# A change to a kernel

A Trainium2 kernel in raw Bass. Each change is traced through the code before it is run; then its result is given, and at the end why.

## The inputs

The reference program's inputs, by name, type and shape:

~~~text
L0_attn_x: float32 [2, 1024, 128]
L0_attn_W_kv_down: float32 [128, 128]
L0_attn_W_k_up: float32 [128, 128]
L0_attn_W_v_up: float32 [128, 128]
L0_attn_W_q: float32 [128, 128]
L0_attn_W_q_rope: float32 [128, 32]
L0_attn_W_k_rope: float32 [128, 32]
L0_attn_W_o: float32 [128, 128]
L0_ffn_Wg: float32 [8, 128]
L0_ffn_W1: float32 [8, 256, 128]
L0_ffn_b1: float32 [8, 256]
L0_ffn_W2: float32 [8, 256, 128]
L0_ffn_b2: float32 [8, 256]
L0_ffn_W3: float32 [8, 128, 256]
L0_ffn_b3: float32 [8, 128]
~~~

## The kernel

This version passes the check below. Parts that the changes do not touch are left out, as marked.

~~~python
from contextlib import ExitStack
import numpy as np
import concourse.bass as bass
from concourse import mybir
F32 = mybir.dt.float32
F16 = mybir.dt.float16
BF16 = mybir.dt.bfloat16
I32 = mybir.dt.int32
U32 = mybir.dt.uint32
ALU = mybir.AluOpType
ACT = mybir.ActivationFunctionType
AX = mybir.AxisListType
PART = 128
BANK = 512
B, T, D = 2, 1024, 128
NH, HD, DR = 16, 8, 32
E, FF = 8, 256
TOK = B * T
NT = TOK // PART
NC = TOK // BANK
TPC = BANK // PART
FJ = FF // PART
G4 = 4
GPB = NH // G4
NG = B * GPB
KT = T // PART
CPB = T // BANK
EPS = 1e-5
KAPPA = 2.0 ** 15
QK_SCALE = 2.0 ** 8
EXP_SCALE = np.float32(1.0) / np.sqrt(np.float32(HD + DR)) / np.float32(QK_SCALE)
NEG = -1e30
HROW, RROW = 3 * HD, 3 * DR
QK_ROWS = HROW + RROW
ALL_ROWS = QK_ROWS + 2
PACK = {}
# ... lines 37 to 41 left out
PACK_COLS = _at
QLO, KHI, QHI, KLO = range(4)
TOPK = 2
SLOT = 2 * PART
SH = SLOT // PART
SLOTS = 2 * -(-(TOK * TOPK // SLOT + E - 1) // 2)
TAB = SLOTS + 2
assert TAB <= 32 and TOK == E * SLOT
XIN = 4
YIN = 16
def columns(g):
    out = []
    for c in range(CPB):
        for kt in range(TPC * (c + 1)):
            out.append((c, kt, max(0, kt * PART - c * BANK), kt >= c * TPC))
    return out
NCOL = len(columns(0))
MID = GPB * NCOL
SCATTER0 = 8
XT0 = 34
def spread(start):
    out, m, n = {}, 0, start
    while m < TOPK * NT:
        k = 2 if start < MID or not columns(0)[n % NCOL][3] else 1
        out[n] = list(range(m, min(m + k, TOPK * NT)))
        m += k
        n += 1
    return out
SCATTERS, GATHERS = spread(SCATTER0), spread(MID)
SCATTERED = max(SCATTERS) + 1
def max_items(g, c):
    if c:
        return [("max1", g, j, i) for j in range(G4) for i in range(KT - 1, TPC - 1, -1)]
    return [("max2", g, j, i) for j in range(0, G4, 2) for i in range(TPC)]
NMAX = sum(len(max_items(0, c)) for c in range(CPB))
# ... lines 77 to 119 left out
def build(nc, x, wpack, w12, w3, b3, rope, kappa, out):
# ... lines 121 to 124 left out
    qkbuf = nc.dram_tensor("qkbuf", [B, NH, HD, 4 * T], F16).ap()
    maxbuf = nc.dram_tensor("maxbuf", [NG, CPB, 2, G4, BANK], F16).ap()
    xbuf = nc.dram_tensor("xbuf", [SLOTS * SLOT, 2 * D], F16).ap()
    ybuf = nc.dram_tensor("ybuf", [SLOTS * SLOT, D], F32).ap()
    with ExitStack() as ctx:
        def sb(name, shape, dt, scope=ctx):
            return scope.enter_context(nc.sbuf_tensor(name, shape, dt))
        def sem(name):
            return ctx.enter_context(nc.semaphore(name))
        acc = sb("acc", [PART, NT, D], F32)
# ... lines 135 to 137 left out
        identh = sb("identh", [PART, PART], F16)
        identb = sb("identb", [PART, PART], BF16)
        causal = sb("causal", [PART, PART], BF16)
        before = sb("before", [PART, PART], F16)
# ... lines 142 to 144 left out
        rope_s = sb("rope_s", [PART, TOK], F16)
# ... lines 146 to 165 left out
        amax = sb("amax", [PART, 8], F32)
        amax_all = sb("amax_all", [PART, 8], F32)
        pow2 = sb("pow2", [PART, 8], F32)
        ipow = sb("ipow", [PART, 8], F32)
        scales = sb("scales", [PART, 10], F32)
        ALPHA, BETA, TMP, A1, IA1, A2, IA2, TMP2 = (scales[:, i:i + 1] for i in range(8))
        b2_s = sb("b2_s", [PART, E * FJ], F32)
        logit = sb("logit", [PART, NT, E], F32)
        top = sb("top", [PART, NT, 8], F32)
        topi = sb("topi", [PART, NT, 8], U32)
        topf = sb("topf", [PART, NT, 8], F32)
        rw = sb("rw", [PART, 4, NT], F32)
# ... lines 178 to 195 left out
            x_rows = sb("x_rows", [PART, NT, 2 * D], F16, scope)
        xs = sb("xs", [PART, SLOTS, 2 * SLOT], F16)
        ys = xs[:, :, :].bitcast(F32)
        with ExitStack() as scope:
            c_t = sb("c_t", [D, TOK], F32, scope)
            rope_m = sb("rope_m", [PART, 2, BANK, 2], F32, scope)
            rope_c = sb("rope_c", [PART, T], F32, scope)
            stats = sb("stats", [PART, NT, 6], F32, scope)
            mv = sb("mv", [PART, NT, 2], F32, scope)
            ln = sb("ln", [PART, 6, NT], F32, scope)
            used = 4 * (TOK + 4 * BANK + T + 8 * NT + 6 * NT)
            sb("gap", [PART, (NH - G4) * 2 * T // 2 - used // 4], F32, scope)
            xn = sb("xn", [PART, NT, D], F32, scope)
            x_t = sb("x_t", [D, TOK], F32, scope)
        stack_b = sb("stack_b", [PART, NH - G4, 2, T], F16)
        probs = sb("probs", [PART, 3, G4, BANK], F32)
        ps = ctx.enter_context(nc.psum_tensor("ps", [PART, 8 * BANK], F32))
        def bank(n, a=0, b=BANK, p0=0, p1=PART):
            return ps[p0:p1, n * BANK + a:n * BANK + b]
        def plane(which, c):
            return planes[c // CPB][:, which, c % CPB * BANK:(c % CPB + 1) * BANK]
        def w(name):
            return pack[:, PACK[name][0]:PACK[name][1]]
        def stack(slot, rows, part, a=0, b=T):
            if slot < G4:
                return stack_a[rows[0]:rows[1], slot, part, a:b]
            return stack_b[rows[0]:rows[1], slot - G4, part, a:b]
        def stacks(first_slot, rows, part):
            if first_slot < G4:
                return stack_a[rows[0]:rows[1], :, part, :]
            return stack_b[rows[0]:rows[1], first_slot - G4:first_slot, part, :]
        ld_x = [sem(f"ld_x{c}") for c in range(NC)]
        ld_pack, ld_w12, ld_w3, ld_b3, ld_rope = (sem(n) for n in ("ld_pack", "ld_w12", "ld_w3", "ld_b3", "ld_rope"))
        pool_const = sem("pool_const")
        amax_done = sem("amax_done")
        amax_red = sem("amax_red")
# ... lines 232 to 235 left out
        sqrt_done = sem("sqrt_done")
        xn_ready = sem("xn_ready")
        xt_ready, xt_done, xrow_done, rows_split = (sem(n) for n in ("xt_ready", "xt_done", "xrow_done", "rows_split"))
        q_ready, qhi_done, qlo_done = (sem(n) for n in ("q_ready", "qhi_done", "qlo_done"))
        c_ready, ct_done = sem("c_ready"), sem("ct_done")
        r_ready, rmul_done, radd_done, rhi_done, rlo_done = (
            sem(n) for n in ("r_ready", "rmul_done", "radd_done", "rhi_done", "rlo_done"))
        k_ready, khi_done, klo_done = (sem(n) for n in ("k_ready", "khi_done", "klo_done"))
        v_ready, v_done = sem("v_ready"), sem("v_done")
        logit_done = sem("logit_done")
        gate_ready, gap_ready, gexp_done, comb_ready = (
            sem(n) for n in ("gate_ready", "gap_ready", "gexp_done", "comb_ready"))
# ... lines 248 to 274 left out
        o_done = sem("o_done")
        out_sem = sem("out_sem")
        block = ctx.enter_context(nc.Block())
        gh = (0, 64)
        @block.sync
        def _(sp):
            xv = x.rearrange("(c t p) d -> c p t d", p=PART, t=TPC)
            for c in range(NC):
                sp.dma_start(acc[:, c * TPC:(c + 1) * TPC, :], xv[c]).then_inc(ld_x[c], 16)
            for i in range(2):
                sp.dma_start(raw12[:, i, :], w12[i]).then_inc(ld_w12, 16)
# ... lines 286 to 289 left out
            def load_group(g):
                b, slot0 = g // GPB, G4 * (g % GPB)
                cols = slice(b * T, (b + 1) * T)
                def rot(rows, part, src):
                    sp.dma_start(stacks(slot0, (HROW + rows[0] * DR, HROW + rows[1] * DR), part),
                                 rope_s[src[0]:src[1], cols].unsqueeze(1).broadcast_to([src[1] - src[0], G4, T])
                                 ).then_inc(load[g], 16)
                rot((0, 2), 0, (0, 64))
                rot((2, 3), 0, (0, 32))
                rot((0, 1), 1, (64, 96))
                rot((1, 3), 1, (64, 128))
                if b == 0:
                    sp.dma_start(stacks(slot0, (QK_ROWS, ALL_ROWS), 1),
                                 kappa.unsqueeze(1).broadcast_to([2, G4, T])).then_inc(load[g], 16)
                heads = qkbuf[b, G4 * (g % GPB):G4 * (g % GPB + 1)].rearrange("j d t -> d j t")
                st = stack_a[:, :] if slot0 == 0 else stack_b[:, slot0 - G4:slot0]
                for r, which in ((0, QLO), (1, QHI)):
                    sp.dma_start(st[r * HD:(r + 1) * HD].rearrange("d j q t -> d j (q t)"),
                                 heads[:, :, which * T:(which + 2) * T]).then_inc(load[g], 16)
                for part, which in ((0, QHI), (1, KHI)):
                    sp.dma_start(st[2 * HD:3 * HD, :, part], heads[:, :, which * T:(which + 1) * T]
                                 ).then_inc(load[g], 16)
            def store_maxima(g, c):
                sp.wait_ge(ring_done, ring_at["mT", g, c] + 1)
                sp.dma_start(maxbuf[g, c].rearrange("s j (i t) -> (s j i) t", t=PART), max_t[:, c, :]
                             ).then_inc(mstore[g][c], 16)
                sp.wait_ge(mstore[g][c], 16)
                slot0 = G4 * (g % GPB)
                st = stack_a[:, :] if slot0 == 0 else stack_b[:, slot0 - G4:slot0]
                sp.dma_start(st[QK_ROWS:ALL_ROWS, :, 0, c * BANK:(c + 1) * BANK], maxbuf[g, c]
                             ).then_inc(mrow[g][c], 16)
            def load_slot(s):
                sp.dma_start(xin[:, s % XIN], xbuf[s * SLOT:(s + 1) * SLOT, :].rearrange("(h p) d -> p h d", p=PART)
                             ).then_inc(slot_in[s % XIN], 16)
            ov = out.rearrange("(c t p) d -> c p t d", p=PART, t=TPC)
            def store_out(b):
                for c in range(CPB):
                    n = b * CPB + c
                    sp.wait_ge(ring_done, ring_at["wo", b, c] + 1)
                    sp.wait_ge(mixed, TOPK * TPC * (n + 1))
                    sp.dma_start(ov[n], acc[:, n * TPC:(n + 1) * TPC, :]).then_inc(out_sem, 16)
            for b in range(B):
                for s in (qhi_done, qlo_done, khi_done, klo_done):
                    sp.wait_ge(s, CPB * (b + 1))
                sp.dma_start(qkbuf[b].rearrange("h d t -> (h d) t"), planes[b].rearrange("p k t -> p (k t)")
                             ).then_inc(qk_store[b], 16)
            sp.wait_ge(rhi_done, 2 * NC)
            sp.wait_ge(rlo_done, 2 * NC)
            sp.wait_ge(qk_store[0], 16)
            load_group(0)
            sp.wait_ge(v_ready, NC)
            sp.wait_ge(xn_ready, NT)
            store_maxima(0, 0)
            load_group(1)
# ... lines 344 to 377 left out
        def _(pool):
# ... lines 379 to 381 left out
            pool.affine_select(out=identf[:, :], in_=identf[:, :], compare_op=ALU.not_equal, fill=1.0, base=0,
                               pattern=[[-1, PART]], channel_multiplier=1).then_inc(pool_const, 1)
            pool.wait_ge(pool_const, 1)
            pool.tensor_copy(identh[:, :], identf[:, :]).then_inc(pool_const, 1)
            pool.tensor_copy(identb[:, :], identf[:, :]).then_inc(pool_const, 1)
            pool.memset(zeros[:, :], 0.0).then_inc(zeros_ready, 1)
            pool.wait_ge(amax_done, 3)
            pool.partition_all_reduce(amax_all[:, 0:3], amax[:, 0:3], PART, bass.bass_isa.ReduceOp.max
                                      ).then_inc(amax_red, 1)
            pool.wait_ge(pool_chain, 2)
            pool.affine_select(out=causal[:, :], in_=causal[:, :], compare_op=ALU.is_ge, fill=NEG, base=0,
                               pattern=[[-1, PART]], channel_multiplier=1).then_inc(pool_const, 1)
            pool.memset(v_aug[:, :, :, HD:HD + 1], 1.0).then_inc(pool_const, 1)
            pool.memset(ones_h[:, :], 1.0).then_inc(pool_chain, 1)
            pool.wait_ge(pool_chain, 3)
            pool.affine_select(out=before[:, :], in_=ones_h[:, :], compare_op=ALU.is_ge, fill=0.0, base=-1,
                               pattern=[[1, PART]], channel_multiplier=-1).then_inc(pool_const, 1)
            for n in range(2 * NC):
                if n == NC:
                    pool.wait_ge(amax_done, 5)
                    pool.partition_all_reduce(amax_all[:, 3:5], amax[:, 3:5], PART, bass.bass_isa.ReduceOp.max
                                              ).then_inc(amax_red, 1)
                    pool.wait_ge(amax_red, 2)
                s, c = divmod(n, NC)
                p0 = gh[s]
                pool.wait_ge(rmul_done, 2 * n + 2)
                m = rope_m[p0:p0 + DR, c % 2, :, :]
                pool.tensor_tensor(m[:, :, 0], m[:, :, 0], m[:, :, 1], ALU.add).then_inc(radd_done, 1)
            pool.wait_ge(xn_ready, NT)
            pool.wait_ge(radd_done, 2 * NC)
            pool.wait_ge(xrow_done, 1)
            pool.tensor_tensor(x_rows[:, :, D:2 * D], xn[:, :, :], x_rows[:, :, 0:D], ALU.subtract
                               ).then_inc(rows_split, 1)
            def split_weights(i, half):
                cols = slice(half * E * FF // 2, (half + 1) * E * FF // 2)
                pool.wait_ge(whi_done, i + 1)
                pool.tensor_tensor(w_lo[:, i, cols], raw12[:, i, cols], w_hi[:, i, cols], ALU.subtract
                                   ).then_inc(wlo_done, 1)
            def scatter(m):
                k, t = m % TOPK, m // TOPK
                if m == 0:
                    pool.wait_ge(filled, 16)
                    pool.wait_ge(rows_ready, 1)
                    pool.wait_ge(rows_split, 1)
                pool.indirect_dma_start(xbuf, bass.IndirectOffsetOnAxis(rows_i[:, k * NT + t:k * NT + t + 1], 0),
                                        x_rows[:, t, :], None, bounds_check=SLOTS * SLOT - 1, oob_is_err=False
                                        ).then_inc(scattered, 16)
            def gather(m):
                k, t = m % TOPK, m // TOPK
                if m == 0:
                    pool.wait_ge(stored, 16 * (SLOTS // 4))
                if m >= YIN:
                    pool.wait_ge(mixed, m - YIN + 1)
                pool.indirect_dma_start(y_in[:, m % YIN, :], None, ybuf,
                                        bass.IndirectOffsetOnAxis(rows_i[:, k * NT + t:k * NT + t + 1], 0),
                                        bounds_check=SLOTS * SLOT - 1, oob_is_err=False
                                        ).then_inc(gathered[m % YIN], 16)
# ... lines 439 to 452 left out
        @block.scalar
        def _(act):
            act.dma_start(pack[:, :], wpack).then_inc(ld_pack, 16)
            act.dma_start(rope_c[0:64, :], rope).then_inc(ld_rope, 16)
            act.dma_start(rope_c[64:128, :], rope).then_inc(ld_rope, 16)
            act.dma_start(b3_sb[:, :], b3).then_inc(ld_b3, 16)
            act.wait_ge(var_ready, 1)
            act.activation(ln[:, 1, :], ln[:, 0, :], ACT.Sqrt).then_inc(sqrt_done, 1)
            for c in range(NC):
                cols = slice(c * BANK, (c + 1) * BANK)
                act.wait_ge(xt_ready, c + 1)
                act.activation(x_t[:, cols], bank(c), ACT.Copy).then_inc(xt_done, 1)
            act.activation(x_rows[:, :, 0:D], xn[:, :, :], ACT.Copy).then_inc(xrow_done, 1)
            act.wait_ge(scales_ready, 1)
            for c in range(NC):
                act.wait_ge(q_ready, c + 1)
                act.activation(plane(QHI, c), bank(4 + c), ACT.Copy, scale=ALPHA
                               ).then_inc(qhi_done, 1)
            for c in range(NC):
                act.wait_ge(c_ready, c + 1)
                act.activation(c_t[:, c * BANK:(c + 1) * BANK], bank(c), ACT.Copy).then_inc(ct_done, 1)
            def rope_hi(s):
                for c in range(NC):
                    p0 = gh[s]
                    act.wait_ge(radd_done, s * NC + c + 1)
                    act.activation(rope_s[p0:p0 + DR, c * BANK:(c + 1) * BANK], rope_m[p0:p0 + DR, c % 2, :, 0],
                                   ACT.Copy, scale=scales[p0:p0 + DR, s:s + 1]).then_inc(rhi_done, 1)
            rope_hi(0)
            for c in range(NC):
                act.wait_ge(k_ready, c + 1)
                act.activation(plane(KHI, c), bank(c), ACT.Copy, scale=BETA
                               ).then_inc(khi_done, 1)
            rope_hi(1)
            for c in range(NC):
                act.wait_ge(v_ready, c + 1)
                act.activation(v_aug[:, c * TPC:(c + 1) * TPC, :, 0:HD],
                               bank(c).rearrange("p (t h d) -> p t h d", t=TPC, h=NH), ACT.Copy).then_inc(v_done, 1)
            act.wait_ge(gap_ready, 1)
            act.activation(rw[:, 1, :], rw[:, 0, :], ACT.Exp).then_inc(gexp_done, 1)
            def gates(s, k):
                act.wait_ge(up_g, s + 1)
                act.wait_ge(b1_done, s + 1)
                for j in range(FJ):
                    ins = act.activation(silu[:, k, j, :], bank(k, j * SLOT, (j + 1) * SLOT), ACT.Silu,
                                         bias=b1_e[:, k, j:j + 1], scale=IA1)
                ins.then_inc(silu_done, 1)
            def output_rows(q):
                act.wait_ge(pv_done, NCOL * (q // CPB) + (TPC, NCOL)[q % CPB])
                if q >= 2:
                    act.wait_ge(ring_ready, ring_at["oT", (q - 2) // CPB, q % CPB] + 1)
                act.activation(o_sb[:, q % 2, :], bank(6 + q % 2), ACT.Copy).then_inc(o_done, 1)
            act.wait_ge(scales_ready, 2)
# ... lines 505 to 533 left out
        def _(pe):
            pe.wait_ge(pool_const, 3)
            for t in range(NT):
                pe.wait_ge(xn_ready, t + 1)
                mm = pe.transpose(bank(t // TPC, t % TPC * PART, t % TPC * PART + PART), xn[:, t, :], identf[:, :])
                if t % TPC == TPC - 1:
                    mm.then_inc(xt_ready, 1)
            pe.wait_ge(ld_pack, 16)
            for c in range(NC):
                pe.wait_ge(xt_done, c + 1)
                pe.matmul(bank(4 + c), w("wq"), x_t[:, c * BANK:(c + 1) * BANK], start=True, stop=True
                          ).then_inc(q_ready, 1)
            for c in range(NC):
                pe.matmul(bank(c), w("wkv"), x_t[:, c * BANK:(c + 1) * BANK], start=True, stop=True
                          ).then_inc(c_ready, 1)
            for c in range(NC):
                pe.wait_ge(qhi_done, c + 1)
                pe.wait_ge(qlo_done, c + 1)
                pe.matmul(bank(4 + c, p1=2 * DR), w("wqr"), x_t[:, c * BANK:(c + 1) * BANK], start=True, stop=True
                          ).then_inc(r_ready, 1)
            for c in range(NC):
                pe.wait_ge(ct_done, c + 1)
                pe.matmul(bank(c), w("wk"), c_t[:, c * BANK:(c + 1) * BANK], start=True, stop=True
                          ).then_inc(k_ready, 1)
            for c in range(NC):
                pe.wait_ge(rmul_done, 2 * c + 2)
                pe.matmul(bank(4 + c, p0=64, p1=64 + 2 * DR), w("wkr"), c_t[:, c * BANK:(c + 1) * BANK],
                          start=True, stop=True).then_inc(r_ready, 1)
            for c in range(NC):
                pe.wait_ge(khi_done, c + 1)
                pe.wait_ge(klo_done, c + 1)
                for t in range(TPC):
                    at = (c * TPC + t) * PART
                    mm = pe.matmul(bank(c, t * PART, (t + 1) * PART), c_t[:, at:at + PART], w("wv"),
                                   start=True, stop=True)
                mm.then_inc(v_ready, 1)
            pe.wait_ge(rmul_done, 2 * NC + 2)
            for t in range(NT):
                mm = pe.matmul(bank(4, t * E, (t + 1) * E), x_t[:, t * PART:(t + 1) * PART], w("wg"),
                               start=True, stop=True)
            mm.then_inc(gate_ready, 1)
            pe.wait_ge(v_done, NC)
            pe.wait_ge(rmul_done, 4 * NC)
            pe.wait_ge(logit_done, 1)
            def up(s, k, e):
                for i, ready in enumerate((up_g, up_v)):
                    for j in range(FJ):
                        dst = bank(2 * i + k, j * SLOT, (j + 1) * SLOT)
                        hi = w_hi[:, i, bass.ds(e + j * PART, PART)]
                        lo = w_lo[:, i, bass.ds(e + j * PART, PART)]
                        x_hi, x_lo = (xs[:, s, a * SLOT:(a + 1) * SLOT] for a in range(2))
                        pe.matmul(dst, hi, x_hi, start=True, stop=False)
                        pe.matmul(dst, hi, x_lo, start=False, stop=False)
                        mm = pe.matmul(dst, lo, x_hi, start=False, stop=True)
                    mm.then_inc(ready, 1)
            def down(k, e):
                parts = [w3_sb[:, bass.ds(e + j * D, D)] for j in range(FJ)]
                for h in range(SH):
                    for j in range(FJ):
                        mm = pe.matmul(bank(4 + k, h * D, (h + 1) * D), hid[:, k, j, h * PART:(h + 1) * PART],
                                       parts[j], start=(j == 0), stop=(j == FJ - 1))
                mm.then_inc(down_ready, 1)
            def experts_of(s, n):
                _, values = nc.values_load_multi_w_load_instructions(
                    etab[0:1, bass.ds(s, n)], engines=[mybir.EngineType.PE], min_val=0, max_val=(E - 1) * FF,
                    skip_runtime_bounds_check_because="DVE has clamped the expert to E - 1")
                return values
# ... lines 601 to 725 left out
            def stacks_loaded(g):
                if g not in loads:
                    loads[g] = True
                    pe.wait_ge(load[g], 16 * (4 + (g < GPB) + 4))
            def run_ring(items):
                for item in items:
                    if item[0] in ("max1", "max2"):
                        stacks_loaded(item[1])
                    ring_job(item)
# ... lines 735 to 762 left out
        def _(dve):
            chained = [0]
            def step(ins):
                chained[0] += 1
                return ins.then_inc(dve_chain, 1)
            def settle():
                dve.wait_ge(dve_chain, chained[0])
            for c in range(NC):
# ... lines 771 to 773 left out
                if c == 0:
                    dve.wait_ge(ld_pack, 16)
                    for n, (a, b) in enumerate((("wq", "wqr"), ("wkv", "wkv"), ("wk", "wkr"))):
                        dve.tensor_reduce(amax[:, n:n + 1], pack[:, PACK[a][0]:PACK[b][1]], AX.X, ALU.max,
                                          apply_absolute_value=True).then_inc(amax_done, 1)
            settle()
            for t in range(NT):
                step(dve.bn_aggr(mv[:, t, :], stats[:, t, :]))
            settle()
            dve.tensor_scalar(ln[:, 0, :], mv[:, :, 1], EPS, None, ALU.add).then_inc(var_ready, 1)
            def powers(a, b):
                step(dve.tensor_scalar(pow2[:, a:b], amax_all[:, a:b], 2.0 ** -30, None, ALU.max))
                settle()
                step(dve.tensor_scalar(pow2[:, a:b].bitcast(I32), pow2[:, a:b].bitcast(I32), 0x7F800000, None,
                                       ALU.bitwise_and))
                settle()
                step(dve.reciprocal(ipow[:, a:b], pow2[:, a:b]))
                settle()
            dve.wait_ge(amax_red, 1)
            powers(0, 3)
            step(dve.tensor_scalar(TMP, pow2[:, 0:1], pow2[:, 1:2], pow2[:, 2:3], ALU.mult, ALU.mult))
# ... lines 795 to 804 left out
            step(dve.reciprocal(BETA, TMP2))
            settle()
            dve.sem_inc(scales_ready, 1)
            dve.wait_ge(sqrt_done, 1)
            step(dve.reciprocal(ln[:, 2, :], ln[:, 1, :]))
            settle()
            step(dve.tensor_tensor(ln[:, 3, :], ln[:, 0, :], ln[:, 2, :], ALU.mult))
            settle()
            step(dve.tensor_tensor(ln[:, 4, :], ln[:, 3, :], ln[:, 1, :], ALU.add))
            settle()
            step(dve.tensor_scalar(ln[:, 2, :], ln[:, 4, :], 0.5, None, ALU.mult))
            settle()
            step(dve.reciprocal(ln[:, 5, :], ln[:, 2, :]))
            settle()
            for t in range(NT):
                dve.tensor_scalar(xn[:, t, :], acc[:, t, :], mv[:, t, 0:1], ln[:, 5, t:t + 1], ALU.subtract, ALU.mult
                                  ).then_inc(xn_ready, 1)
            def low(plane_lo, plane_hi, b0, scale, hi_done, done):
                for c in range(NC):
                    dve.wait_ge(hi_done, c + 1)
                    dve.scalar_tensor_tensor(out=plane(plane_lo, c), in0=bank(b0 + c), scalar=scale,
                                             in1=plane(plane_hi, c), op0=ALU.mult, op1=ALU.subtract
                                             ).then_inc(done, 1)
            def rope_low(s, c):
                p0 = gh[s]
                cols = slice(c * BANK, (c + 1) * BANK)
                dve.wait_ge(rhi_done, s * NC + c + 1)
                dve.scalar_tensor_tensor(out=rope_s[p0 + DR:p0 + 2 * DR, cols], in0=rope_m[p0:p0 + DR, c % 2, :, 0],
                                         scalar=scales[p0:p0 + DR, s:s + 1], in1=rope_s[p0:p0 + DR, cols],
                                         op0=ALU.mult, op1=ALU.subtract).then_inc(rlo_done, 1)
            def rotate(s):
                p0 = gh[s]
                for c in range(NC):
                    dve.wait_ge(r_ready, s * NC + c + 1)
                    if c >= 2:
                        rope_low(s, c - 2)
                        dve.wait_ge(rlo_done, s * NC + c - 1)
                    at = c % CPB * BANK
                    for m in range(2):
                        q0 = p0 + m * DR
                        dve.tensor_tensor(rope_m[p0:p0 + DR, c % 2, :, m], bank(4 + c, p0=q0, p1=q0 + DR),
                                          rope_c[q0:q0 + DR, at:at + BANK], ALU.mult).then_inc(rmul_done, 1)
                rope_low(s, NC - 2)
                rope_low(s, NC - 1)
            low(QLO, QHI, 4, ALPHA, qhi_done, qlo_done)
            dve.wait_ge(ld_rope, 32)
            rotate(0)
            low(KLO, KHI, 0, BETA, khi_done, klo_done)
            dve.wait_ge(ld_w12, 32)
            for i in range(2):
                dve.tensor_reduce(amax[:, 3 + i:4 + i], raw12[:, i, :], AX.X, ALU.max,
                                  apply_absolute_value=True).then_inc(amax_done, 1)
            rotate(1)
            dve.wait_ge(amax_red, 2)
            powers(3, 5)
            for n, (a, ia) in enumerate(((A1, IA1), (A2, IA2))):
                step(dve.tensor_scalar(a, ipow[:, 3 + n:4 + n], 2.0 ** 13, None, ALU.mult))
                step(dve.tensor_scalar(ia, pow2[:, 3 + n:4 + n], 2.0 ** -13, None, ALU.mult))
            settle()
            dve.sem_inc(scales_ready, 1)
            step(dve.tensor_scalar(b2_s[:, :], w("b2"), A2, None, ALU.mult))
            dve.wait_ge(gate_ready, 1)
            dve.tensor_copy(logit[:, :, :], bank(4, 0, NT * E).rearrange("p (t e) -> p t e", e=E)
                            ).then_inc(logit_done, 1)
            dve.wait_ge(logit_done, 1)
            for t in range(NT):
                step(dve.max(top[:, t, :], logit[:, t, :]))
            settle()
            dve.tensor_tensor(rw[:, 0, :], top[:, :, 1], top[:, :, 0], ALU.subtract).then_inc(gap_ready, 1)
            iota = w("iota")
            def along(a, n):
                return a.unsqueeze(1).broadcast_to([PART, n, a.shape[1]])
            def across(a, n):
                return a.unsqueeze(2).broadcast_to([PART, a.shape[1], n])
            def route_choices():
                for t in range(NT):
                    step(dve.max_index(topi[:, t, :], top[:, t, :], logit[:, t, :]))
                settle()
                step(dve.tensor_copy(topf[:, :, :], topi[:, :, :]))
                settle()
                for n in range(TOPK):
                    step(dve.tensor_tensor(eq[:, n], across(topf[:, :, n], E), along(iota[:, 0:E], NT), ALU.is_equal))
                settle()
                dve.tensor_tensor(sel[:, :, :], eq[:, 0], eq[:, 1], ALU.add).then_inc(sel_ready, 1)
            def route_rows():
                total, slots_of, end, start, limit = (per_e[:, i] for i in range(5))
# ... lines 891 to 912 left out
            def route_table():
                end = per_e[:, 2]
                step(dve.tensor_tensor(slot_e[:, 0], along(end, TAB), across(iota[:, 0:TAB], E), ALU.is_le))
                settle()
                step(dve.tensor_reduce(slot_f[:, 0], slot_e[:, 0], AX.X, ALU.add))
                settle()
                step(dve.tensor_scalar(slot_f[:, 1], slot_f[:, 0], float(E - 1), None, ALU.min))
                settle()
                step(dve.tensor_scalar(etab[:, :], slot_f[:, 1], float(FF), None, ALU.mult))
                step(dve.tensor_tensor(slot_e[:, 1], along(iota[:, 0:E], TAB), across(slot_f[:, 1], E), ALU.is_equal))
                settle()
            def route_biases(biases, table):
                for j in range(FJ):
                    step(dve.tensor_tensor(slot_e[:, 0], slot_e[:, 1],
                                           along(biases.rearrange("p (e j) -> p j e", j=FJ)[:, j], TAB), ALU.mult))
                    settle()
                    step(dve.tensor_reduce(table[:, j], slot_e[:, 0], AX.X, ALU.add))
                    settle()
# ... lines 931 to 957 left out
            def bias(s, k):
                dve.tensor_scalar(b1_e[:, k, :], b1_t[:, :, s], 1.0, None, ALU.mult).then_inc(b1_done, 1)
            def hidden(s, k):
                dve.wait_ge(silu_done, s + 1)
                dve.wait_ge(up_v, s + 1)
                dve.wait_ge(down_ready, s + 1)
                for j in range(FJ):
                    ins = dve.scalar_tensor_tensor(out=hid[:, k, j, :], in0=bank(2 + k, j * SLOT, (j + 1) * SLOT),
                                                   scalar=b2_t[:, j, bass.ds(s, 1)], in1=silu[:, k, j, :],
                                                   op0=ALU.add, op1=ALU.mult)
                ins.then_inc(hid_done, 1)
            def output(s, k):
                dve.wait_ge(down_ready, 2 + s + 1)
                dve.tensor_copy(ys[:, s, :], bank(4 + k, 0, SH * D)).then_inc(y_done, 1)
# ... lines 972 to 986 left out
            def into_acc(ins):
                sums[0] += 1
                ins.then_inc(acc_done, 1)
            def mix(m):
                k, t = m % TOPK, m // TOPK
                dve.wait_ge(gathered[m % YIN], 16 * (m // YIN + 1))
                if sums[0]:
                    dve.wait_ge(acc_done, sums[0])
                into_acc(dve.scalar_tensor_tensor(out=acc[:, t, :], in0=y_in[:, m % YIN, :], scalar=wmix[:, k, t:t + 1],
                                                  in1=acc[:, t, :], op0=ALU.mult, op1=ALU.add))
                dve.sem_inc(mixed, 1)
# ... lines 998 to 1073 left out
def kernel(**inputs):
# ... lines 1075 to 1078 left out
    def both(wr):
        return np.concatenate([wr, wr[:, h:], wr[:, :h]], axis=1)
    def by_half(b):
        return b.reshape(E, FJ, PART).transpose(2, 0, 1).reshape(PART, E * FJ)
    f32 = np.float32
    freq = (f32(1.0) / np.power(f32(10000.0), np.arange(0, DR, 2, dtype=f32) / f32(DR))).astype(f32)
    angle = np.outer(np.arange(T, dtype=f32), freq).astype(f32)
    cos, sin = np.cos(angle).T, np.sin(angle).T
    pack = np.concatenate([
        a["L0_attn_W_q"], both(a["L0_attn_W_q_rope"]), a["L0_attn_W_kv_down"], a["L0_attn_W_k_up"],
        both(a["L0_attn_W_k_rope"]), a["L0_attn_W_v_up"], a["L0_attn_W_o"], a["L0_ffn_Wg"].T,
        by_half(a["L0_ffn_b1"]), by_half(a["L0_ffn_b2"]),
        np.broadcast_to(np.arange(32, dtype=f32), (PART, 32))], axis=1)
    arrays = {
# ... lines 1093 to 1095 left out
                         a["L0_ffn_W2"].transpose(2, 0, 1).reshape(D, E * FF)]),
        "w3": a["L0_ffn_W3"].reshape(E, D, FJ, PART).transpose(3, 0, 2, 1).reshape(PART, E * FJ * D),
        "b3": a["L0_ffn_b3"],
        "rope": np.concatenate([cos, cos, -sin, sin], axis=0),
        "kappa": np.full((2, T), KAPPA, np.float16),
    }
    arrays = {k: np.ascontiguousarray(v) for k, v in arrays.items()}
    nc = bacc.Bacc("TRN2", target_bir_lowering=False, num_devices=1)
    args = [nc.dram_tensor(k, v.shape, mybir.dt.from_np(v.dtype), kind="ExternalInput").ap()
            for k, v in arrays.items()]
    out = nc.dram_tensor("out", (TOK, D), F32, kind="ExternalOutput").ap()
# ... lines 1107 to 1110 left out
~~~

## The check

Each version is built for the chip and then run in the instruction-level simulator with its race detector on. The run must end, and the outputs must be finite and agree with the reference within bounds. A version can fail by a data race, a semaphore race, a deadlock, NaN or inf, wrong values, a read of memory that it has not written, or a refusal by the build. The simulator fills memory that was never written with NaN and refuses most reads of bytes that still belong to an earlier tile. The race detector takes semaphore waits and drains, with what follows from them, as order. Queue order serves between TensorE's matmuls and transposes, except in the row-tile case below; on another engine it does not order a compute instruction's write after an earlier compute instruction's read, whatever the distance. It also counts as data races, when nothing orders them, two engines on one PSUM bank and 32-partition quadrant, reads included; two matmuls from different row tiles of one tiling mode into one bank and quadrant; and two Pool instructions in which different Q7 cores both read or both write the same 16 partitions, the cores being counted from each operand's start partition. A wait on an engine's compute instruction covers its earlier compute instructions. Most reads of SBUF or PSUM bytes last written under another tensor's name are refused, padding included.

## Change 1, to the kernel above

~~~diff
--- before.py
+++ after.py
@@ -198,12 +198,14 @@
         ys = xs[:, :, :].bitcast(F32)
         with ExitStack() as scope:
             c_t = sb("c_t", [D, TOK], F32, scope)
-            rope_m = sb("rope_m", [PART, 2, BANK, 2], F32, scope)
-            rope_c = sb("rope_c", [PART, T], F32, scope)
+            rope_m = sb("rope_m", [PART, 2, NT, 2 * DR], F32, scope)
+            rope_sum = sb("rope_sum", [PART, 2, NT, DR], F32, scope)
+            rope_hl = sb("rope_hl", [PART, NT, 4, DR], F16, scope)
+            rope_c = sb("rope_c", [PART, KT, 2 * DR], F32, scope)
             stats = sb("stats", [PART, NT, 6], F32, scope)
             mv = sb("mv", [PART, NT, 2], F32, scope)
             ln = sb("ln", [PART, 6, NT], F32, scope)
-            used = 4 * (TOK + 4 * BANK + T + 8 * NT + 6 * NT)
+            used = 4 * (TOK + 2 * NT * 2 * DR + 2 * NT * DR + NT * 2 * DR + KT * 2 * DR + 14 * NT)
             sb("gap", [PART, (NH - G4) * 2 * T // 2 - used // 4], F32, scope)
             xn = sb("xn", [PART, NT, D], F32, scope)
             x_t = sb("x_t", [D, TOK], F32, scope)
@@ -238,8 +240,8 @@
         xt_ready, xt_done, xrow_done, rows_split = (sem(n) for n in ("xt_ready", "xt_done", "xrow_done", "rows_split"))
         q_ready, qhi_done, qlo_done = (sem(n) for n in ("q_ready", "qhi_done", "qlo_done"))
         c_ready, ct_done = sem("c_ready"), sem("ct_done")
-        r_ready, rmul_done, radd_done, rhi_done, rlo_done = (
-            sem(n) for n in ("r_ready", "rmul_done", "radd_done", "rhi_done", "rlo_done"))
+        r_ready, rmul_done, radd_done, rhi_done, rlo_done, rt_ready, rope_done = (
+            sem(n) for n in ("r_ready", "rmul_done", "radd_done", "rhi_done", "rlo_done", "rt_ready", "rope_done"))
         k_ready, khi_done, klo_done = (sem(n) for n in ("k_ready", "khi_done", "klo_done"))
         v_ready, v_done = sem("v_ready"), sem("v_done")
         logit_done = sem("logit_done")
@@ -275,7 +277,6 @@
         o_done = sem("o_done")
         out_sem = sem("out_sem")
         block = ctx.enter_context(nc.Block())
-        gh = (0, 64)
         @block.sync
         def _(sp):
             xv = x.rearrange("(c t p) d -> c p t d", p=PART, t=TPC)
@@ -333,8 +334,7 @@
                     sp.wait_ge(s, CPB * (b + 1))
                 sp.dma_start(qkbuf[b].rearrange("h d t -> (h d) t"), planes[b].rearrange("p k t -> p (k t)")
                              ).then_inc(qk_store[b], 16)
-            sp.wait_ge(rhi_done, 2 * NC)
-            sp.wait_ge(rlo_done, 2 * NC)
+            sp.wait_ge(rope_done, B)
             sp.wait_ge(qk_store[0], 16)
             load_group(0)
             sp.wait_ge(v_ready, NC)
@@ -396,22 +396,13 @@
             pool.wait_ge(pool_chain, 3)
             pool.affine_select(out=before[:, :], in_=ones_h[:, :], compare_op=ALU.is_ge, fill=0.0, base=-1,
                                pattern=[[1, PART]], channel_multiplier=-1).then_inc(pool_const, 1)
-            for n in range(2 * NC):
-                if n == NC:
-                    pool.wait_ge(amax_done, 5)
-                    pool.partition_all_reduce(amax_all[:, 3:5], amax[:, 3:5], PART, bass.bass_isa.ReduceOp.max
-                                              ).then_inc(amax_red, 1)
-                    pool.wait_ge(amax_red, 2)
-                s, c = divmod(n, NC)
-                p0 = gh[s]
-                pool.wait_ge(rmul_done, 2 * n + 2)
-                m = rope_m[p0:p0 + DR, c % 2, :, :]
-                pool.tensor_tensor(m[:, :, 0], m[:, :, 0], m[:, :, 1], ALU.add).then_inc(radd_done, 1)
             pool.wait_ge(xn_ready, NT)
-            pool.wait_ge(radd_done, 2 * NC)
             pool.wait_ge(xrow_done, 1)
             pool.tensor_tensor(x_rows[:, :, D:2 * D], xn[:, :, :], x_rows[:, :, 0:D], ALU.subtract
                                ).then_inc(rows_split, 1)
+            pool.wait_ge(amax_done, 5)
+            pool.partition_all_reduce(amax_all[:, 3:5], amax[:, 3:5], PART, bass.bass_isa.ReduceOp.max
+                                      ).then_inc(amax_red, 1)
             def split_weights(i, half):
                 cols = slice(half * E * FF // 2, (half + 1) * E * FF // 2)
                 pool.wait_ge(whi_done, i + 1)
@@ -453,8 +444,7 @@
         @block.scalar
         def _(act):
             act.dma_start(pack[:, :], wpack).then_inc(ld_pack, 16)
-            act.dma_start(rope_c[0:64, :], rope).then_inc(ld_rope, 16)
-            act.dma_start(rope_c[64:128, :], rope).then_inc(ld_rope, 16)
+            act.dma_start(rope_c[:, :, :], rope).then_inc(ld_rope, 16)
             act.dma_start(b3_sb[:, :], b3).then_inc(ld_b3, 16)
             act.wait_ge(var_ready, 1)
             act.activation(ln[:, 1, :], ln[:, 0, :], ACT.Sqrt).then_inc(sqrt_done, 1)
@@ -462,27 +452,25 @@
                 cols = slice(c * BANK, (c + 1) * BANK)
                 act.wait_ge(xt_ready, c + 1)
                 act.activation(x_t[:, cols], bank(c), ACT.Copy).then_inc(xt_done, 1)
-            act.activation(x_rows[:, :, 0:D], xn[:, :, :], ACT.Copy).then_inc(xrow_done, 1)
+            for c in range(NC):
+                act.wait_ge(c_ready, c + 1)
+                act.activation(c_t[:, c * BANK:(c + 1) * BANK], bank(c), ACT.Copy).then_inc(ct_done, 1)
             act.wait_ge(scales_ready, 1)
             for c in range(NC):
                 act.wait_ge(q_ready, c + 1)
-                act.activation(plane(QHI, c), bank(4 + c), ACT.Copy, scale=ALPHA
-                               ).then_inc(qhi_done, 1)
-            for c in range(NC):
-                act.wait_ge(c_ready, c + 1)
-                act.activation(c_t[:, c * BANK:(c + 1) * BANK], bank(c), ACT.Copy).then_inc(ct_done, 1)
-            def rope_hi(s):
-                for c in range(NC):
-                    p0 = gh[s]
-                    act.wait_ge(radd_done, s * NC + c + 1)
-                    act.activation(rope_s[p0:p0 + DR, c * BANK:(c + 1) * BANK], rope_m[p0:p0 + DR, c % 2, :, 0],
-                                   ACT.Copy, scale=scales[p0:p0 + DR, s:s + 1]).then_inc(rhi_done, 1)
-            rope_hi(0)
+                act.activation(plane(QHI, c), bank(4 + c), ACT.Copy, scale=ALPHA).then_inc(qhi_done, 1)
             for c in range(NC):
                 act.wait_ge(k_ready, c + 1)
-                act.activation(plane(KHI, c), bank(c), ACT.Copy, scale=BETA
-                               ).then_inc(khi_done, 1)
-            rope_hi(1)
+                act.activation(plane(KHI, c), bank(c), ACT.Copy, scale=BETA).then_inc(khi_done, 1)
+            for s in range(2):
+                act.wait_ge(radd_done, s + 1)
+                act.activation(rope_hl[:, :, 2 * s, :], rope_sum[:, s], ACT.Copy, scale=scales[:, s:s + 1]
+                               ).then_inc(rhi_done, 1)
+            for b in range(B):
+                act.wait_ge(rt_ready, b + 1)
+                act.activation(rope_s[:, b * T:(b + 1) * T], bank(4 + b).bitcast(F16), ACT.Copy
+                               ).then_inc(rope_done, 1)
+            act.activation(x_rows[:, :, 0:D], xn[:, :, :], ACT.Copy).then_inc(xrow_done, 1)
             for c in range(NC):
                 act.wait_ge(v_ready, c + 1)
                 act.activation(v_aug[:, c * TPC:(c + 1) * TPC, :, 0:HD],
@@ -541,24 +529,26 @@
             pe.wait_ge(ld_pack, 16)
             for c in range(NC):
                 pe.wait_ge(xt_done, c + 1)
-                pe.matmul(bank(4 + c), w("wq"), x_t[:, c * BANK:(c + 1) * BANK], start=True, stop=True
-                          ).then_inc(q_ready, 1)
-            for c in range(NC):
                 pe.matmul(bank(c), w("wkv"), x_t[:, c * BANK:(c + 1) * BANK], start=True, stop=True
                           ).then_inc(c_ready, 1)
             for c in range(NC):
-                pe.wait_ge(qhi_done, c + 1)
-                pe.wait_ge(qlo_done, c + 1)
-                pe.matmul(bank(4 + c, p1=2 * DR), w("wqr"), x_t[:, c * BANK:(c + 1) * BANK], start=True, stop=True
-                          ).then_inc(r_ready, 1)
+                pe.matmul(bank(4 + c), w("wq"), x_t[:, c * BANK:(c + 1) * BANK], start=True, stop=True
+                          ).then_inc(q_ready, 1)
             for c in range(NC):
                 pe.wait_ge(ct_done, c + 1)
                 pe.matmul(bank(c), w("wk"), c_t[:, c * BANK:(c + 1) * BANK], start=True, stop=True
                           ).then_inc(k_ready, 1)
-            for c in range(NC):
-                pe.wait_ge(rmul_done, 2 * c + 2)
-                pe.matmul(bank(4 + c, p0=64, p1=64 + 2 * DR), w("wkr"), c_t[:, c * BANK:(c + 1) * BANK],
-                          start=True, stop=True).then_inc(r_ready, 1)
+            def rotary(s, source, weights):
+                for b in range(B):
+                    pe.wait_ge(qhi_done, 2 * s + b + 1)
+                    pe.wait_ge(qlo_done, 2 * s + b + 1)
+                    for t in range(KT):
+                        at = (b * KT + t) * PART
+                        mm = pe.matmul(bank(4 + 2 * s + b, t * 2 * DR, (t + 1) * 2 * DR), source[:, at:at + PART],
+                                       weights, start=True, stop=True)
+                    mm.then_inc(r_ready, 1)
+            rotary(0, x_t, w("wqr"))
+            rotary(1, c_t, w("wkr"))
             for c in range(NC):
                 pe.wait_ge(khi_done, c + 1)
                 pe.wait_ge(klo_done, c + 1)
@@ -567,13 +557,19 @@
                     mm = pe.matmul(bank(c, t * PART, (t + 1) * PART), c_t[:, at:at + PART], w("wv"),
                                    start=True, stop=True)
                 mm.then_inc(v_ready, 1)
-            pe.wait_ge(rmul_done, 2 * NC + 2)
+            pe.wait_ge(rhi_done, 2)
+            pe.wait_ge(rlo_done, 2)
+            for b in range(B):
+                for t in range(KT):
+                    mm = pe.transpose(bank(4 + b, t * PART // 2, (t + 1) * PART // 2).bitcast(F16),
+                                      rope_hl[:, b * KT + t].rearrange("p k d -> p (k d)"), identh[:, :])
+                mm.then_inc(rt_ready, 1)
             for t in range(NT):
-                mm = pe.matmul(bank(4, t * E, (t + 1) * E), x_t[:, t * PART:(t + 1) * PART], w("wg"),
+                mm = pe.matmul(bank(6, t * E, (t + 1) * E), x_t[:, t * PART:(t + 1) * PART], w("wg"),
                                start=True, stop=True)
             mm.then_inc(gate_ready, 1)
             pe.wait_ge(v_done, NC)
-            pe.wait_ge(rmul_done, 4 * NC)
+            pe.wait_ge(rope_done, B)
             pe.wait_ge(logit_done, 1)
             def up(s, k, e):
                 for i, ready in enumerate((up_g, up_v)):
@@ -781,6 +777,20 @@
                 step(dve.bn_aggr(mv[:, t, :], stats[:, t, :]))
             settle()
             dve.tensor_scalar(ln[:, 0, :], mv[:, :, 1], EPS, None, ALU.add).then_inc(var_ready, 1)
+            dve.wait_ge(sqrt_done, 1)
+            step(dve.reciprocal(ln[:, 2, :], ln[:, 1, :]))
+            settle()
+            step(dve.tensor_tensor(ln[:, 3, :], ln[:, 0, :], ln[:, 2, :], ALU.mult))
+            settle()
+            step(dve.tensor_tensor(ln[:, 4, :], ln[:, 3, :], ln[:, 1, :], ALU.add))
+            settle()
+            step(dve.tensor_scalar(ln[:, 2, :], ln[:, 4, :], 0.5, None, ALU.mult))
+            settle()
+            step(dve.reciprocal(ln[:, 5, :], ln[:, 2, :]))
+            settle()
+            for t in range(NT):
+                dve.tensor_scalar(xn[:, t, :], acc[:, t, :], mv[:, t, 0:1], ln[:, 5, t:t + 1], ALU.subtract, ALU.mult
+                                  ).then_inc(xn_ready, 1)
             def powers(a, b):
                 step(dve.tensor_scalar(pow2[:, a:b], amax_all[:, a:b], 2.0 ** -30, None, ALU.max))
                 settle()
@@ -805,56 +815,43 @@
             step(dve.reciprocal(BETA, TMP2))
             settle()
             dve.sem_inc(scales_ready, 1)
-            dve.wait_ge(sqrt_done, 1)
-            step(dve.reciprocal(ln[:, 2, :], ln[:, 1, :]))
-            settle()
-            step(dve.tensor_tensor(ln[:, 3, :], ln[:, 0, :], ln[:, 2, :], ALU.mult))
-            settle()
-            step(dve.tensor_tensor(ln[:, 4, :], ln[:, 3, :], ln[:, 1, :], ALU.add))
-            settle()
-            step(dve.tensor_scalar(ln[:, 2, :], ln[:, 4, :], 0.5, None, ALU.mult))
-            settle()
-            step(dve.reciprocal(ln[:, 5, :], ln[:, 2, :]))
-            settle()
-            for t in range(NT):
-                dve.tensor_scalar(xn[:, t, :], acc[:, t, :], mv[:, t, 0:1], ln[:, 5, t:t + 1], ALU.subtract, ALU.mult
-                                  ).then_inc(xn_ready, 1)
             def low(plane_lo, plane_hi, b0, scale, hi_done, done):
                 for c in range(NC):
                     dve.wait_ge(hi_done, c + 1)
                     dve.scalar_tensor_tensor(out=plane(plane_lo, c), in0=bank(b0 + c), scalar=scale,
                                              in1=plane(plane_hi, c), op0=ALU.mult, op1=ALU.subtract
                                              ).then_inc(done, 1)
-            def rope_low(s, c):
-                p0 = gh[s]
-                cols = slice(c * BANK, (c + 1) * BANK)
-                dve.wait_ge(rhi_done, s * NC + c + 1)
-                dve.scalar_tensor_tensor(out=rope_s[p0 + DR:p0 + 2 * DR, cols], in0=rope_m[p0:p0 + DR, c % 2, :, 0],
-                                         scalar=scales[p0:p0 + DR, s:s + 1], in1=rope_s[p0:p0 + DR, cols],
+            def rotate(s):
+                for b in range(B):
+                    dve.wait_ge(r_ready, 2 * s + b + 1)
+                    dve.tensor_tensor(rope_m[:, s, b * KT:(b + 1) * KT],
+                                      bank(4 + 2 * s + b).rearrange("p (t d) -> p t d", d=2 * DR),
+                                      rope_c[:, :, :], ALU.mult).then_inc(rmul_done, 1)
+                dve.wait_ge(rmul_done, 2 * s + 2)
+                dve.tensor_tensor(rope_sum[:, s], rope_m[:, s, :, 0:DR], rope_m[:, s, :, DR:2 * DR], ALU.add
+                                  ).then_inc(radd_done, 1)
+            low(QLO, QHI, 4, ALPHA, qhi_done, qlo_done)
+            low(KLO, KHI, 0, BETA, khi_done, klo_done)
+            dve.wait_ge(ld_rope, 16)
+            for s in range(2):
+                rotate(s)
+            for s in range(2):
+                dve.wait_ge(rhi_done, s + 1)
+                dve.scalar_tensor_tensor(out=rope_hl[:, :, 2 * s + 1, :], in0=rope_sum[:, s],
+                                         scalar=scales[:, s:s + 1], in1=rope_hl[:, :, 2 * s, :],
                                          op0=ALU.mult, op1=ALU.subtract).then_inc(rlo_done, 1)
-            def rotate(s):
-                p0 = gh[s]
-                for c in range(NC):
-                    dve.wait_ge(r_ready, s * NC + c + 1)
-                    if c >= 2:
-                        rope_low(s, c - 2)
-                        dve.wait_ge(rlo_done, s * NC + c - 1)
-                    at = c % CPB * BANK
-                    for m in range(2):
-                        q0 = p0 + m * DR
-                        dve.tensor_tensor(rope_m[p0:p0 + DR, c % 2, :, m], bank(4 + c, p0=q0, p1=q0 + DR),
-                                          rope_c[q0:q0 + DR, at:at + BANK], ALU.mult).then_inc(rmul_done, 1)
-                rope_low(s, NC - 2)
-                rope_low(s, NC - 1)
-            low(QLO, QHI, 4, ALPHA, qhi_done, qlo_done)
-            dve.wait_ge(ld_rope, 32)
-            rotate(0)
-            low(KLO, KHI, 0, BETA, khi_done, klo_done)
+            dve.wait_ge(gate_ready, 1)
+            dve.tensor_copy(logit[:, :, :], bank(6, 0, NT * E).rearrange("p (t e) -> p t e", e=E)
+                            ).then_inc(logit_done, 1)
+            dve.wait_ge(logit_done, 1)
+            for t in range(NT):
+                step(dve.max(top[:, t, :], logit[:, t, :]))
+            settle()
+            dve.tensor_tensor(rw[:, 0, :], top[:, :, 1], top[:, :, 0], ALU.subtract).then_inc(gap_ready, 1)
             dve.wait_ge(ld_w12, 32)
             for i in range(2):
                 dve.tensor_reduce(amax[:, 3 + i:4 + i], raw12[:, i, :], AX.X, ALU.max,
                                   apply_absolute_value=True).then_inc(amax_done, 1)
-            rotate(1)
             dve.wait_ge(amax_red, 2)
             powers(3, 5)
             for n, (a, ia) in enumerate(((A1, IA1), (A2, IA2))):
@@ -863,14 +860,6 @@
             settle()
             dve.sem_inc(scales_ready, 1)
             step(dve.tensor_scalar(b2_s[:, :], w("b2"), A2, None, ALU.mult))
-            dve.wait_ge(gate_ready, 1)
-            dve.tensor_copy(logit[:, :, :], bank(4, 0, NT * E).rearrange("p (t e) -> p t e", e=E)
-                            ).then_inc(logit_done, 1)
-            dve.wait_ge(logit_done, 1)
-            for t in range(NT):
-                step(dve.max(top[:, t, :], logit[:, t, :]))
-            settle()
-            dve.tensor_tensor(rw[:, 0, :], top[:, :, 1], top[:, :, 0], ALU.subtract).then_inc(gap_ready, 1)
             iota = w("iota")
             def along(a, n):
                 return a.unsqueeze(1).broadcast_to([PART, n, a.shape[1]])
@@ -1083,7 +1072,7 @@
     f32 = np.float32
     freq = (f32(1.0) / np.power(f32(10000.0), np.arange(0, DR, 2, dtype=f32) / f32(DR))).astype(f32)
     angle = np.outer(np.arange(T, dtype=f32), freq).astype(f32)
-    cos, sin = np.cos(angle).T, np.sin(angle).T
+    cos, sin = np.cos(angle), np.sin(angle)
     pack = np.concatenate([
         a["L0_attn_W_q"], both(a["L0_attn_W_q_rope"]), a["L0_attn_W_kv_down"], a["L0_attn_W_k_up"],
         both(a["L0_attn_W_k_rope"]), a["L0_attn_W_v_up"], a["L0_attn_W_o"], a["L0_ffn_Wg"].T,
@@ -1096,7 +1085,7 @@
                          a["L0_ffn_W2"].transpose(2, 0, 1).reshape(D, E * FF)]),
         "w3": a["L0_ffn_W3"].reshape(E, D, FJ, PART).transpose(3, 0, 2, 1).reshape(PART, E * FJ * D),
         "b3": a["L0_ffn_b3"],
-        "rope": np.concatenate([cos, cos, -sin, sin], axis=0),
+        "rope": np.concatenate([cos, cos, -sin, sin], axis=1).reshape(KT, PART, 2 * DR).transpose(1, 0, 2),
         "kappa": np.full((2, T), KAPPA, np.float16),
     }
     arrays = {k: np.ascontiguousarray(v) for k, v in arrays.items()}
~~~

### Trace

1. Hunks in order.
   - The scope's tensors: `rope_m` and `rope_c` reshaped, `rope_sum` and `rope_hl` added, `used` recomputed.
   - Semaphores `rt_ready` and `rope_done` added; `gh` removed.
   - sp waits on `rope_done` in place of `rhi_done`/`rlo_done`.
   - Pool loses its eight rope adds, and the second all-reduce moves behind the `x_rows` subtract.
   - act: one `rope` load; the `c_t` copies come earlier; rope hi, `rope_s` evacuation and the `x_rows` copy come later.
   - PE: wkv before wq, `rotary`, fp16 transposes into banks 4 and 5, wg into bank 6.
   - DVE: LayerNorm tail earlier, new `rotate`, logits before the weight maxima.
   - Host: rope table token-major.

2. Space. In bytes per partition: `c_t` 8192, `rope_m` 2·16·64·4 = 8192, `rope_sum` 4096, `rope_hl` 16·4·32·2 = 4096, `rope_c` 8·64·4 = 2048, `stats` + `mv` + `ln` 896. The sum is 27520. `used` is 4·(2048+2048+1024+1024+512+224) = 27520. The gap is 12288 − 6880 = 5408 words, so `xn` still starts at 49152, where `stack_b` ends and `probs` starts. The peak is unchanged.

3. Does `load_group(1)` overwrite live bytes? It writes 0..16384 of `stack_b`, over `c_t` and `rope_m`. sp has waited `rope_done` 2. That follows `rt_ready`, then `rlo_done` 2 on DVE, which is behind both adds that read `rope_m`. The last `c_t` readers are the wv matmuls, and `v_ready` NC covers them. The next 16 KiB hold `rope_sum`, `rope_hl`, `rope_c`, `stats`, `mv` and `ln`. The transposes read `rope_hl` before `rt_ready`; the rest is covered by `rlo_done` and `xn_ready` NT.

4. PE banks on the first pass. wkv writes bank c after `xt_done` c+1. wq writes banks 4..7, never used before. wk overwrites bank c after `ct_done` c+1. `rotary(0)` writes bank 4+b after `qhi_done`, `qlo_done` ≥ b+1; `rotary(1)` writes 6+b with thresholds 3 and 4. Each threshold is exactly the reader of that bank. Eight tiles of 64 columns fill 512. All of `x_t` is ready from the wkv loop's waits, and all of `c_t` from the wk loop's waits.

5. Rotation values. Columns 0:32 are `wr`, multiplied by cos, cos; columns 32:64 are the swapped halves, multiplied by −sin, sin. The table `[T, 64]` reshaped to `[8, 128, 64]` and transposed gives partition p and tile t the token 128t+p. The matmul puts token 128t+p on partition p of tile t. For b=1 the product goes to tiles 8..15 and reuses `rope_c` tiles 0..7, since positions restart per batch. The add waits for `rmul_done` 2, then 4. All shapes are [128,8,64] and [128,16,32].

6. Hi and lo. act writes `rope_hl[:, :, 0]` and `[:, :, 2]` after `radd_done` 1 and 2. DVE writes indices 1 and 3 after `rhi_done` 1 and 2, which also brings back its own add. Scales 0 and 1 are ALPHA and BETA, complete before `scales_ready` 1. Every fp16 byte of `rope_hl` is written before PE passes `rhi_done` 2 and `rlo_done` 2.

7. Are the transposes legal? The input is 128×128 fp16 and contiguous, the identity is `identh`, and the output is 64 fp32 words viewed as 128 fp16. The output keeps the input dtype, which the Trainium skill's PSUM page requires of a transpose. That page also warns that 2-byte elements are written in pairs into whole words; the runs are even in length and start at t·256 bytes, so each element lands at its own address. `identh` is the second `pool_const` increment, and PE waits 3. Output rows come as q hi 0–31, q lo 32–63, k hi 64–95, k lo 96–127, which is what `rot` slices from `rope_s`.

8. Bank conflicts around them. Banks 4 and 5 were last read by `rotate(0)`; `rhi_done` 2 follows both adds. act reads bank 4 after `rt_ready` 1 while PE writes bank 5, a different bank. The act read is 1024 fp16, one 2 KiB bank, and ScalarE may read PSUM at any dtype. wg goes to bank 6, whose reader in `rotate(1)` is covered by the same wait. DVE reads it after `gate_ready`. PE then waits `v_done`, `rope_done` 2 and `logit_done` before later uses of banks 0..7.

9. Is there a wait cycle? act needs `c_ready` before `scales_ready`; PE emits c with only `xt_done`. DVE produces `xn` before scales and needs only `sqrt_done`. wk needs `ct_done`, already done on act before scales. Rotary needs Q's high and low planes, not K. DVE's K low needs `k_ready`, which PE issues before rotary. DVE waits for `gate_ready`, and PE reaches it after `rlo_done` 2, which DVE emitted earlier. Pool waits `xrow_done`, which act emits after `rope_done`; that needs nothing from the second reduction. DVE emits `amax_done` 5 before waiting `amax_red` 2. No cycle is visible.

10. What went with Pool's removed loop? Its wait `amax_red` 2 stood before adds on 32 partitions from start 64, whose core counting differs. Those adds are gone. The subtract before the reduction covers all 128 partitions and touches other bytes. The next printed Pool work, `split_weights`, waits `whi_done`. The operations between are partly left out.

11. Could `probs` overwrite `xn` while the moved `x_rows` work still reads it? `probs[:, 0]` lies on `xn`. act reads `xn` before `xrow_done`, Pool subtracts after it, and the reduction follows on Pool. The wait on `amax_red` 2 covers Pool's earlier subtract, and DVE raises `scales_ready` to 2 only after it. act waits `scales_ready` 2 before the section left out that follows. So an act write of `probs` there is ordered after both reads. The last `x_t` readers are the wg matmuls, before `gate_ready` and the later PE work.

12. Could the later `x_rows` write hit an alias? Its allocation is unchanged and its scope is partly left out. `xs` takes 24·512·2 = 24576 bytes; `x_rows` takes 8192. The scatter waits `rows_split`, which follows both halves being written. Any use of its bytes under another name there is not printed.

13. Remaining semaphores. `ld_rope` has one DMA and a wait of 16. `rmul_done`, `radd_done` and `rlo_done` come from DVE only, `rhi_done` and `rope_done` from act only, `rt_ready` from PE only. Printed old thresholds such as 2·NC and 4·NC are all replaced. Waits inside left-out routines cannot be read.

14. Weighing. The riskiest new access is the fp16 transpose into banks 4 and 5 with its fp16 act read. It is closed by `pe.wait_ge(rhi_done, 2)`, `pe.wait_ge(rlo_done, 2)` and `act.wait_ge(rt_ready, b + 1)`. The moved `xn` reads are closed through `amax_red` and `scales_ready`. No fault follows from the printed lines, so a pass is forecast, with some doubt left for hidden lines.

Verdict before the run: it passes the check (chance of passing: 80 in 100).

### Result

The version failed with a data race.

~~~text
RaceCondition: Single-core race (core 0)
READ(causal) without proper synchronization with prior op WRITE(causal) which is Pool instruction #14, but this READ is only synchronized with Pool instructions through #13.
Prior Instruction I-303 :  PL TensorScalarAffineSelect out=[dt.bfloat16@causal_set:[[128, 128], [1, 128]]] in=[R[Pool_val_-246811958_304], dt.bfloat16@causal_set:[[128, 128], [1, 128]]] base=0 pattern=[[-1, 128]] channel_multiplier=1 compare_op=AluOpType.is_ge fill_value=nan  update:S[pool_const]++1
Current Instruction I-1827 :  PE Matmult out=[dt.float32@ps_set:[[4096, 128], [1, 128]]] in=[dt.bfloat16@causal_set:[[128, 128], [1, 128]], dt.bfloat16@identb_set:[[128, 128], [1, 128]]] start_tensor_calc=False stop_tensor_calc=True tile_size=(128, 128) tile_position=(0, 0) 
Prior Instruction Traceback:
  File 
~~~

## Trying a fix

PE's I-1827 reads `causal`, the moving or stationary partner of `identb`, while known Pool order ends at #13; Pool #14 is the causal `affine_select`. The message is cut after the prior traceback begins. PE's printed wait is `pool_const` 3, covering only `identf`, `identh`, `identb`. Formerly order came indirectly: each `radd_done` add stood after the constants on Pool, act's `rope_hi` waited for it, DVE's `rope_low` followed, and PE waited `rmul_done` 4·NC. Deleting Pool's add loop cut that path; `scales_ready` 1 brings only the first all-reduce. `causal` is the fourth printed increment, the `v_aug` ones fifth, `before` sixth. PE must wait for 6: this covers all three and the earlier `ones_h`. Placing it after `logit_done` leaves earlier PE work unheld.

~~~diff
--- before.py
+++ after.py
@@ -572,4 +572,5 @@
             pe.wait_ge(rope_done, B)
             pe.wait_ge(logit_done, 1)
+            pe.wait_ge(pool_const, 6)
             def up(s, k, e):
                 for i, ready in enumerate((up_g, up_v)):
~~~

PE now passes only after Pool's sixth constant, so later reads of `causal`, the `v_aug` ones and `before` are ordered. Pool reaches that increment after `amax_done` 3 and its own chain, needing nothing from later PE work, so no cycle arises. The count 6 assumes that left-out lines 379 to 381 raise `pool_chain`, as its wait for 2 suggests. Another order carried by the removed loop may still surface in left-out code. Chance of passing: 82 in 100.

The patched version passed the check.

The pass confirms that PE has enough Pool order once it waits for 6. The patch cures the fault and keeps the whole change; it was not run on a chip. PE now waits for `before` too, which the mask alone did not need. That lines 379 to 381 raise `pool_chain`, and do not raise `pool_const`, was guessed, as they are left out; the count 6 rests on both. Raising PE's opening wait from 3 to 6 is another place, at the price of holding the first transposes behind Pool's all-reduce.

## Why change 1 failed

The try names one of two covers. Removing Pool's adds would not alone have bared the mask: in the passing kernel the logit copy also stood behind `dve.wait_ge(amax_red, 2)`, so `logit_done` implied Pool's second reduction, which follows all of Pool's constants. Change 1 moved that copy ahead of the wait, and so the second cover went too.

The deciding rule is the check's: a read of what another engine wrote needs a wait, direct or through a chain of waits, that follows the write, and a wait on an engine's compute instruction covers its earlier compute instructions.

The Trainium skill's architecture page calls unsynchronised access to the same memory by independent engines a real hazard. A late Pool would let PE read an unfinished mask on a chip; how likely that is was not run.

The trace in hindsight. Step 10 is the place. It asked "What went with Pool's removed loop?" but named only the `amax_red` 2 wait and the partition counting. It never followed `radd_done`, whose increment changed engine from Pool to DVE.

Step 13 then took "Printed old thresholds such as 2·NC and 4·NC are all replaced" as enough. `rope_done` replaces the bank guard, but not the Pool order that `rmul_done` 4·NC had carried. Step 8 listed the final PE waits, `v_done`, `rope_done` and `logit_done`, without asking which of them still reached Pool's constants. Step 9 looked at the DVE order only for a cycle, and missed that the logit copy now precedes `amax_red` 2.

Step 7 had `pool_const` 3 in hand for `identh` and could have counted on through the increments. That PE reads the mask lies in lines left out: before the message it could only be suspected from the name `causal` and its bf16 partner `identb`. The loss of both covers was visible in the printed lines; whether a left-out wait still stood in for them was not. The patched version supplies the order with one wait.

To carry over. When work moves off an engine or is reordered past a wait, list the earlier writes and reads of that engine, such as constants built at the start, and check that each later access on another engine that conflicts with one of them still has a wait chain behind it.
